# A change to a kernel

A Trainium2 kernel in Tile. Each change is traced through the code before it is run; then its result is given, and at the end why.

## The inputs

The reference program's inputs, by name, type and shape:

~~~text
x: float32 [16, 128, 1024]
ctx_4096: float32 [16, 128, 1024]
g_xattn: float32 [1]
g_ffn: float32 [1]
L0_xattn_Wq: float32 [1024, 1024]
L0_xattn_Wk: float32 [1024, 256]
L0_xattn_Wv: float32 [1024, 256]
L0_xattn_Wo: float32 [1024, 1024]
L0_ffn_W_gate: float32 [2752, 1024]
L0_ffn_W_up: float32 [2752, 1024]
L0_ffn_W_down: float32 [1024, 2752]
~~~

## The kernel

This version passes the check below.

~~~python
import math
from contextlib import ExitStack
import concourse.bass as bass
import concourse.tile as tile
from concourse import bass_isa, mybir
from concourse._compat import with_exitstack
from concourse.bass import ts
from concourse.masks import make_identity
F32 = mybir.dt.float32
F32R = mybir.dt.float32r
AF = mybir.ActivationFunctionType
ALU = mybir.AluOpType
PSUM = bass.MemoryType.PSUM
DRAM = bass.MemoryType.DRAM
P = 128
NTOK = 2048
D = 1024
KT = D // P
FF = 2752
NFT = 22
KV = 8
G = 4
HD = 32
TB = 512
ONES = 16
VW = 2 * HD + ONES
NBLK = NTOK // TB
BPB = TB // P
EPS = 1e-5
SCALE = 1.0 / math.sqrt(HD)
KQ = KT // 2
NGRP = NTOK // (2 * TB)
CHUNKS = (range(0, 8), range(8, 16), range(16, 22))
BANK = {1: "x", 2: "y", 3: "z", 4: "x", 5: "z", 6: "x", 7: "x"}
ORDER = (1, 5, 6, 2, 7, 3, 4)
QUARTERS = ("m6", "m7", "m3", "m4")
MOST, REST, ALL = slice(0, TB // 2), slice(TB // 2, TB), slice(0, TB)
FIRST = ((1, ALL), (2, ALL), (6, MOST), (5, MOST), (7, MOST), (5, REST), (6, REST), (7, REST), (3, ALL), (4, ALL))
LEAD = 20
RATE = 0.99
@with_exitstack
def flamingo_kernel(ctx: ExitStack, tc: tile.TileContext, x, ctxt, gx, gf, wqkv, wo, wgu, wd, out):
    nc = tc.nc
    def pool(name, side=None, space=None):
        kw = {"name": name, "bufs": 1}
        if side:
            kw["side"] = side
        if space:
            kw["space"] = space
        return tc.tile_pool(**kw)
    cst = ctx.enter_context(pool("cst", "left"))
    dr = ctx.enter_context(pool("dr", None, DRAM))
    mA = ctx.enter_context(pool("mA", "right"))
    fx = ctx.enter_context(pool("fx", "right"))
    ident = cst.tile([P, P], F32, name="ident")
    make_identity(nc, ident)
    mhalf = cst.tile([P, 1], F32, name="mhalf")
    nc.gpsimd.memset(mhalf, -0.5)
    gate = cst.tile([P, 2], F32, name="gate")
    nc.sync.dma_start(gate[:, 0:1], gx.partition_broadcast(P))
    nc.sync.dma_start(gate[:, 1:2], gf.partition_broadcast(P))
    tg = cst.tile([P, 3], F32, name="tg")
    nc.scalar.activation(tg[:, 0:2], gate, AF.Tanh)
    nc.vector.tensor_scalar(tg[:, 2:3], tg[:, 1:2], -1.0, None, ALU.mult)
    qd, kd, vd = ([None] * NBLK for _ in range(3))
    for t in range(NBLK):
        qd[t] = dr.tile([KV // 2, 2, HD, 2 * G, TB], F32, name=f"qd{t}")
        kd[t] = dr.tile([2, HD, KV, TB], F32, name=f"kd{t}")
        vd[t] = dr.tile([TB, KV * VW], F32, name=f"vd{t}")
    od, rd, x1d = ([None] * (NTOK // P) for _ in range(3))
    for b in range(NTOK // P):
        od[b] = dr.tile([KV, VW, G, P], F32, name=f"od{b}")
        rd[b] = dr.tile([KV, G, P], F32, name=f"rd{b}")
        x1d[b] = dr.tile([P, D], F32, name=f"x1d{b}")
    hd = [[dr.tile([BPB, P, len(c), 2 * P], F32, name=f"hd{i}{g}") for g in range(NGRP)] for i, c in enumerate(CHUNKS)]
    def f32(a):
        return a.bitcast(F32)
    def split(h, l, src):
        nc.scalar.copy(h, src)
        nc.vector.tensor_tensor(l, src, f32(h), ALU.subtract)
    def mm3(ps, lh, ll, rh, rl, first, last):
        nc.tensor.matmul(ps, lh, rh, start=first, stop=False)
        nc.tensor.matmul(ps, lh, rl, start=False, stop=False)
        nc.tensor.matmul(ps, ll, rh, start=False, stop=last)
    def moments(st, i, half):
        if st is None:
            st = cst.tile([P, 2, 6], F32, name="bst", tag="bst", bufs=2)
        nc.vector.bn_stats(st[:, i, :], half)
        return st
    rs_ = cst.tile([P, NTOK // P], F32, name="rs_")
    nb_ = cst.tile([P, NTOK // P], F32, name="nb_")
    def layernorm(st, b):
        mv = cst.tile([P, 2], F32, name="mv", tag="mv", bufs=2)
        nc.vector.bn_aggr(mv, st)
        ve = cst.tile([P, 1], F32, name="ve", tag="ve", bufs=2)
        nc.vector.tensor_scalar(ve, mv[:, 1:2], EPS, None, ALU.add)
        nm = cst.tile([P, 1], F32, name="nm", tag="nm", bufs=2)
        nc.vector.tensor_scalar(nm, mv[:, 0:1], -1.0, None, ALU.mult)
        rs, nb = rs_[:, b : b + 1], nb_[:, b : b + 1]
        nc.gpsimd.tensor_tensor(rs, ve, mhalf, ALU.pow)
        nc.gpsimd.tensor_tensor(nb, nm, rs, ALU.mult)
        return rs, nb
    def projections(pp, ps_, quarters, hooks):
        seq = [(g, u) for g in range(NGRP) for u in (8, 9, 10, 11, *range(8))]
        ready, at, raws = [], [0], {}
        def room():
            return pp.tile([P, D], F32, name="raw4", tag="raw4", bufs=4)
        def bank():
            return ps_.tile([P, TB], F32, name="mm", tag="mm", bufs=4)
        def wload(i):
            if i < len(seq):
                raws[i] = room()
                nc.sync.dma_start(raws[i], wqkv[seq[i][1]])
        def wsplit():
            i = at[0]
            if i < len(seq):
                wh = pp.tile([P, D], F32R, name="wh", tag="wh", bufs=2)
                wl = pp.tile([P, D], F32R, name="wl", tag="wl", bufs=2)
                split(wh, wl, raws.pop(i))
                ready.append((wh, wl))
                at[0] += 1
                wload(i + 1)
        ctx_, craws = {}, {}
        def ctx_load(g, i):
            if g < NGRP and i < 2 * KQ:
                a, k = divmod(i, KQ)
                craws[i] = room()
                nc.sync.dma_start(
                    craws[i].rearrange("p (k t) -> p k t", k=2),
                    ctxt[ts(k, 2 * P), ts(2 * g + a, TB)].rearrange("(k p) t -> p k t", p=P),
                )
        def ctx_split(g, i):
            if g < NGRP:
                a, k = divmod(i, KQ)
                if k % 2 == 0:
                    n = QUARTERS[2 * a + k // 2]
                    ctx_[g, a, k // 2] = mA.tile([P, 2, KQ, TB], F32R, name=n, tag=n)
                c = ctx_[g, a, k // 2]
                s = slice(2 * (k % 2), 2 * (k % 2) + 2)
                split(c[:, 0, s], c[:, 1, s], craws.pop(i).rearrange("p (k t) -> p k t", k=2))
        xs, xn = {}, {}
        def xn_room():
            e = [
                fx.tile([P, KQ, TB], F32R, name="raw", tag="raw", bufs=2),
                fx.tile([P, KQ, TB], F32R, name="raw", tag="raw", bufs=2),
                fx.tile([P, KQ, TB], F32R, name="sum", tag="sum"),
                fx.tile([P, KQ, TB], F32R, name="sta", tag="sta"),
            ]
            o = [pp.tile([P, KQ, TB], F32R, name=f"xn{i}", tag=f"xn{i}") for i in range(4)]
            return [[z[0:2], z[2:4]] for z in (e, o)]
        def x_load(b):
            xs[b] = room()
            nc.sync.dma_start(xs[b], x[ts(b, P), :])
        def stats(b):
            st = moments(None, 0, xs[b][:, :512])
            layernorm(moments(st, 1, xs[b][:, 512:]), b)
        def normed(b):
            nc.vector.tensor_scalar(xs[b], xs[b], rs_[:, b : b + 1], nb_[:, b : b + 1], ALU.mult, ALU.add)
        def transposed(b):
            x_ = xs.pop(b)
            hl = xn[b // (2 * BPB)][b // BPB % 2]
            for h in range(2):
                pt = bank().rearrange("p (i t) -> p i t", t=P)
                for i in range(4):
                    nc.tensor.transpose(pt[:, i, :], x_[:, ts(4 * h + i, P)], ident)
                split(hl[0][h][:, :, ts(b % BPB, P)], hl[1][h][:, :, ts(b % BPB, P)], pt)
        def evacuate(ps, dst):
            e = pp.tile([P, 2, TB], F32R, name="e", tag="e", bufs=2)
            split(e[:, 0, :], e[:, 1, :], ps)
            nc.sync.dma_start(dst.rearrange("s d h t -> (d h) s t"), f32(e))
        vts = []
        for i in range(2):
            vts.append(pp.tile([P, KV, VW], F32R, name=f"vt{i}"))
            one = cst.tile([P, 1], F32, name=f"one{i}")
            nc.gpsimd.memset(one, 1.0)
            nc.gpsimd.tensor_copy(vts[i][:, :, HD : HD + ONES], one.unsqueeze(2).to_broadcast([P, KV, ONES]))
        def wo_load(i):
            z, k = i // 2, 2 * (i % 2)
            r = KQ * (z % 2) + k
            craws[i] = room()
            nc.sync.dma_start(
                craws[i].rearrange("p (k t) -> p k t", k=2), wo[r : r + 2, :, ts(z // 2, TB)].rearrange("k p d -> p k d")
            )
        def wo_split(i):
            z, k = i // 2, 2 * (i % 2)
            n = QUARTERS[z]
            if k == 0:
                quarters[n] = mA.tile([P, 2, KQ, TB], F32R, name=n, tag=n)
            m = quarters[n]
            split(m[:, 0, k : k + 2], m[:, 1, k : k + 2], craws.pop(i).rearrange("p (k t) -> p k t", k=2))
        todo = {}
        def at_step(g, q, *fns):
            todo.setdefault((g, q), []).extend(fns)
        def step(g, q):
            for fn in todo.pop((g, q), []):
                fn()
        n = 2 * BPB
        QS = 16
        for g in range(NGRP):
            first = g == 0
            for q in (0, 6, 8, 14, 16, 22, 24, 30, 32, 38, 40, 46):
                at_step(g, q, wsplit)
            for b in range(n):
                i = g * n + b
                if first:
                    q = (8, 9, 11, 12, 14, 15, 17, 18)[b]
                    at_step(g, q, lambda i=i: (stats(i), normed(i)))
                    at_step(g, q + 1, lambda i=i: transposed(i))
                    if b + 2 < n:
                        at_step(g, q + 1, lambda i=i: x_load(i + 2))
                else:
                    q = 2 * b
                    at_step(g, q, lambda i=i: normed(i))
                    at_step(g, q + 1, lambda i=i: transposed(i))
                    if b + 2 < n:
                        at_step(g, q + 1, lambda i=i: x_load(i + 2))
            if first:
                for b in range(n):
                    at_step(g, QS + b // 2 * 2 + 2 + b % 2, lambda b=n + b: x_load(b))
                    at_step(g, QS + b // 2 * 2 + 4 + b % 2, lambda b=n + b: (stats(b), xs.pop(b)))
                for i in range(n):
                    at_step(g, QS + 12 + 2 * i, lambda i=i: ctx_load(1, i))
                    at_step(g, QS + 14 + 2 * i if i < n - 1 else QS + 27, lambda i=i: ctx_split(1, i))
                for b in range(2):
                    at_step(g, QS + 30 + b, lambda b=n + b: x_load(b))
            else:
                for i in range(n):
                    at_step(g, QS - 1 + 2 * i, lambda i=i: wo_load(i))
                    at_step(g, QS + 1 + 2 * i, lambda i=i: wo_split(i))
                for q, fns in hooks.items():
                    at_step(g, QS + q, *fns)
        wload(0)
        for i in range(2):
            ctx_load(0, i)
        wsplit()
        for i in range(n):
            ctx_split(0, i)
            ctx_load(0, i + 2)
            if i == n - 3:
                x_load(0)
                x_load(1)
        for g in range(NGRP):
            xn[g] = xn_room()
            q = 0
            wk = []
            for a in range(2):
                for f in range(2):
                    if a == 0:
                        wk.append(ready.pop(0))
                    wh, wl = wk[f]
                    ps = bank()
                    for k in range(KT):
                        if k % 4 == 0:
                            step(g, q)
                            q += 1
                        c = ctx_[g, a, k // 4]
                        mm3(
                            ps, wh[:, ts(k, P)], wl[:, ts(k, P)], c[:, 0, k % 4], c[:, 1, k % 4], k == 0, k == KT - 1
                        )
                        if k == 3:
                            yield
                    evacuate(ps, kd[2 * g + a][:, ts(f, HD // 2)])
                    yield
            wv = []
            for a in range(2):
                acc = [bank() for _ in range(2)]
                acc = [acc[b // 2][:, ts(b % 2, 256)] for b in range(BPB)]
                for h in range(2):
                    if a == 0:
                        wv.append(ready.pop(0))
                    wh, wl = wv[h]
                    c = ctx_[g, a, h]
                    for b in range(BPB):
                        if b % 2 == 0:
                            step(g, q)
                            q += 1
                        for k in range(KQ):
                            s = ts(k, 256)
                            mm3(
                                acc[b], c[:, 0, k, ts(b, P)], c[:, 1, k, ts(b, P)], wh[:, s], wl[:, s],
                                h == k == b % 2 == 0, h == 1 and k == KQ - 1 and b % 2 == 1,
                            )
                        if b % 2:
                            if h == 1:
                                for i in (b - 1, b):
                                    vt = vts[i % 2]
                                    pv = acc[i].rearrange("p (h d) -> p h d", d=HD)
                                    split(vt[:, :, HD + ONES :], vt[:, :, :HD], pv)
                                    nc.sync.dma_start(
                                        vd[2 * g + a][ts(i, P), :], f32(vt).rearrange("p h d -> p (h d)")
                                    )
                            yield
            use = {}
            order = [(f + d, a) for f in (0, 2, 4, 6) for a in range(2) for d in range(2)]
            for f, a in order:
                if f not in use:
                    use[f] = ready.pop(0)
                wh, wl = use[f]
                xh, xl = xn[g][a]
                ps = bank()
                for k in range(KT):
                    h, kk = divmod(k, 4)
                    if kk == 0:
                        step(g, q)
                        q += 1
                    mm3(ps, wh[:, ts(k, P)], wl[:, ts(k, P)], xh[h][:, kk], xl[h][:, kk], k == 0, k == KT - 1)
                    if k == 3:
                        yield
                evacuate(ps, qd[2 * g + a][f // 2, :, ts(f % 2, HD // 2)])
                yield
    def attention(ap, ps_, cells, gap, lags, npr, nq, nb):
        units = [(m, j) for m in range(len(cells)) for j in range(2)]
        ks, vs, qs, ss, pr, mx, ph, pl, po = ({} for _ in range(9))
        done = {}
        later = {}
        def load_k(m):
            if m < len(cells):
                t, c, b = cells[m]
                bt = ts(b, P)
                ks[m] = ap.tile([96, 2, P], F32R, name="ks", tag="ks", bufs=2)
                h = slice(2 * c, 2 * c + 2)
                nc.sync.dma_start(f32(ks[m][:HD]), kd[t][0, :, h, bt])
                nc.sync.dma_start(f32(ks[m][HD:]), kd[t].rearrange("s d h t -> (s d) h t")[:, h, bt])
        def load_v(m):
            if m < len(cells):
                t, c, b = cells[m]
                vs[m] = ap.tile([P, 2, VW], F32R, name="vta", tag="vta", bufs=2)
                nc.sync.dma_start(
                    f32(vs[m]).rearrange("p h d -> p (h d)"), vd[t][ts(b, P), 2 * c * VW : (2 * c + 2) * VW]
                )
        def load_q(n):
            if n < len(units):
                m, j = units[n]
                t, c, b = cells[m]
                qs[n] = ap.tile([96, G, P], F32R, name="qs", tag="qs", bufs=nq)
                src = qd[t][c, :, :, ts(j, G), ts(b, P)]
                nc.sync.dma_start(f32(qs[n][: 2 * HD]), src.rearrange("s d h t -> (s d) h t"))
                nc.sync.dma_start(f32(qs[n][2 * HD :]), src[0])
        def scores(n):
            m, j = units[n]
            ss[n] = ps_.tile([P, TB], F32, name="sc", tag="sc", bufs=nb)
            nc.tensor.matmul(ss[n], ks[m][:, j, :], qs.pop(n), start=True, stop=True)
            load_q(n + nq)
            if j == 1:
                ks.pop(m)
                load_k(m + 2)
        def take(n):
            pr[n] = ap.tile([P, TB], F32, name="pr", tag="pr", bufs=npr)
            nc.scalar.copy(pr[n], ss.pop(n))
            mx[n] = ap.tile([P, TB], F32, name="mx", tag="mx")
            nc.gpsimd.partition_all_reduce(mx[n], pr[n], P, bass_isa.ReduceOp.max)
        def shift(n):
            nc.vector.tensor_tensor(pr[n], pr[n], mx.pop(n), ALU.subtract)
        def expo(n):
            nc.scalar.activation(pr[n], pr[n], AF.Exp, scale=SCALE)
            ph[n] = ap.tile([P, TB], F32R, name="ph", tag="ph", bufs=2)
            nc.scalar.copy(ph[n], pr[n])
        def rest(n):
            pl[n] = ap.tile([P, TB], F32R, name="pl", tag="pl", bufs=2)
            nc.vector.tensor_tensor(pl[n], pr.pop(n), f32(ph[n]), ALU.subtract)
        def gather(n):
            m, j = units[n]
            po[n] = ps_.tile([P, TB], F32, name="av", tag="av", bufs=nb)
            nc.tensor.matmul(po[n][:VW], vs[m][:, j, :], ph.pop(n), start=True, stop=False)
            nc.tensor.matmul(po[n][:VW], vs[m][:, j, :], pl.pop(n), start=False, stop=True)
            if j == 1:
                vs.pop(m)
                load_v(m + 2)
        def leave(n, i):
            m, j = units[n]
            t, c, b = cells[m]
            os_ = ap.tile([VW, G, P], F32, name="os", tag="os", bufs=2)
            copy = nc.vector.tensor_copy if gap == 1 and n % 2 else nc.scalar.copy
            copy(os_.rearrange("p g t -> p (g t)"), po.pop(n)[:VW])
            bb, k = t * BPB + b, 2 * c + j
            nc.sync.dma_start(od[bb][2 * (k % 4) + k // 4], os_)
            done[bb] = done.get(bb, 0) + 1
            if done[bb] == KV:
                rc = ap.tile([P, 32], F32, name="rc", tag="rc", bufs=2)
                def fetch():
                    nc.sync.dma_start(rc, od[bb][:, HD].rearrange("k g (r x) -> k (g r) x", x=32))
                def invert():
                    nc.vector.reciprocal(rc, rc)
                    nc.sync.dma_start(rd[bb].rearrange("k g (r x) -> (k g r) x", x=32), rc)
                later.setdefault(i + gap, []).append(fetch)
                later.setdefault(i + 4 * gap, []).append(invert)
        for n in range(nq):
            if n < 2:
                load_k(n)
            load_q(n)
        for m in range(2):
            load_v(m)
        for _ in range(4):
            yield
        n_units = len(units)
        steps = dict(zip((scores, take, shift, expo, rest, gather, leave), lags))
        order = (gather, scores, take, shift, expo, rest, leave) if gap == 1 else (rest, shift, scores, take, gather, leave, expo)
        last = (n_units - 1) * gap + max(lags)
        i = 0
        while i <= last or later:
            for fn in later.pop(i, []):
                fn()
            for fn in order:
                n = i - steps[fn]
                if n >= 0 and n % gap == 0 and n // gap < n_units:
                    n //= gap
                    if fn is leave:
                        leave(n, i)
                    else:
                        fn(n)
            yield
            i += 1
    fp = mB = psB = None
    def stile(i):
        n = "abc"[i]
        return (fx if i == 0 else fp).tile([P, 2, 2, KQ, P], F32R, name=f"st{n}", tag=f"st{n}")
    class Outer:
        def __init__(self, g):
            self.g = g
            self.raw, self.rr, self.o, self.xr, self.st = ({} for _ in range(5))
        def load(self, i):
            if i >= 2 * BPB:
                return
            b = self.g * 2 * BPB + i
            raw = fx.tile([P, 2, KV, P], F32, name="raw", tag="raw", bufs=2)
            src = od[b].rearrange("(k z) d g t -> z k d (g t)", z=2)
            for i_, d in enumerate((slice(HD + ONES, VW), slice(0, HD))):
                for z in range(2):
                    nc.sync.dma_start(raw[:, i_, ts(z, G)].rearrange("p g t -> p (g t)"), src[z, :, d])
            rr = fx.tile([P, 2, KV, P], F32, name="sum", tag="sum")[:, 0]
            for k in range(KV // 2):
                row = rd[b][2 * k : 2 * k + 2].rearrange("z g t -> (z g t)")
                nc.sync.dma_start(rr[ts(k, HD)].rearrange("p h t -> p (h t)"), row.partition_broadcast(HD))
            self.raw[i], self.rr[i] = raw, rr
        def rows(self, i):
            if i >= 2 * BPB:
                return
            b = self.g * 2 * BPB + i
            self.xr[i] = []
            for j in range(2):
                c = fp.tile([P, TB], F32, name="c", tag="c", bufs=5)
                nc.sync.dma_start(c, x[ts(b, P), ts(j, TB)])
                self.xr[i].append(c)
        def norm(self, i):
            raw = self.raw[i]
            nc.vector.tensor_tensor(raw[:, 0], raw[:, 0], raw[:, 1], ALU.add)
            nc.vector.tensor_tensor(raw[:, 0], raw[:, 0], self.rr.pop(i), ALU.mult)
        def part(self, i):
            raw = self.raw.pop(i)
            o = stile((i + 1) % 3 if i else 0)
            split(o[:, 0].rearrange("p h k t -> p (h k) t"), o[:, 1].rearrange("p h k t -> p (h k) t"), raw[:, 0])
            self.o[i] = o
        def product(self, i, cb, j, before=(None, None)):
            o = self.o[i]
            ps = psB.tile([P, TB], F32, name=f"b{'xz'[j]}", tag=f"b{'xz'[j]}", bufs=2)
            for h in range(2):
                if before[h]:
                    before[h]()
                w = cb[QUARTERS[2 * j + h]]
                for k in range(KQ):
                    mm3(ps, o[:, 0, h, k], o[:, 1, h, k], w[:, 0, k], w[:, 1, k], h == k == 0, h == 1 and k == KQ - 1)
            s = self.xr[i][j]
            nc.vector.scalar_tensor_tensor(s, ps, tg[:, 0:1], s, ALU.mult, ALU.add)
            b = self.g * 2 * BPB + i
            nc.sync.dma_start(x1d[b][:, ts(j, TB)], s)
            self.st[i] = moments(self.st.get(i), j, s)
        def second(self, i, meanwhile=None):
            rs, nb = layernorm(self.st.pop(i), self.g * 2 * BPB + i)
            z = fp.tile([P, 2, TB], F32, name="std", tag="std")
            if meanwhile:
                meanwhile()
            for j in range(2):
                nc.scalar.activation(z[:, j], self.xr[i][j], AF.Identity, bias=nb, scale=rs)
            self.xr[i] = z
        def transposed(self, i, mq):
            z = self.xr.pop(i)
            for q in range(2):
                pt = psB.tile([P, 4, P], F32, name=f"b{'yz'[q]}", tag=f"b{'yz'[q]}", bufs=2)
                for k in range(4):
                    nc.tensor.transpose(pt[:, k, :], z[:, q, ts(k, P)], ident)
                nc.scalar.copy(mq[q, i // BPB][:, :, ts(i % BPB, P)], pt)
    def still(raw, n, eng):
        sb = {}
        a = [[raw[:, i, j] for j in range(2)] for i in range(2)]
        s_ = fx.tile([P, 4, KQ, P], F32, name="sum", tag="sum")
        s1, s2, s3, s4 = (s_[:, i, :n] for i in (1, 0, 2, 3))
        sub, tt = ALU.subtract, eng.tensor_tensor
        def pair(i, names, src):
            k = len(names)
            c = stile(i) if i < 3 else fp.tile([P, 2, 1, KQ, P], F32R, name="std", tag="std")
            split(c[:, 0, :k, :n], c[:, 1, :k, :n], src)
            for i, name in enumerate(names):
                sb[name] = c[:, :, i]
        def first():
            tt(s1, a[1][0], a[1][1], sub)
            tt(s2, s1, a[0][0], sub)
            pair(0, (1, 2), raw[:, 0])
        def second():
            tt(s3, a[0][0], a[1][0], sub)
            tt(s4, a[0][1], s2, ALU.add)
            pair(1, (6, 5), s_[:, 0:2, :n])
        def third():
            pair(2, (7, 3), s_[:, 2:4, :n])
        def fourth():
            pair(3, (4,), raw[:, 1, 1:2])
        return sb, [first, second, third, fourth]
    def product(ps, st, mv, n, start, cols):
        for k in range(n):
            lh, ll, rh, rl = st[:, 0, k], st[:, 1, k], mv[:, 0, k, cols], mv[:, 1, k, cols]
            for i, (l_, r_) in enumerate(((lh, rh), (lh, rl), (ll, rh))):
                nc.tensor.matmul(
                    ps, l_, r_, start=start and k == i == 0, stop=k == n - 1 and i == 2, skip_group_check=not start
                )
    def mtile(name):
        return (mA if name in QUARTERS else mB).tile([P, 2, KQ, TB], F32R, name=name, tag=name)
    class Gated:
        def __init__(self, g, f):
            self.g, self.f, self.n = g, f, KQ
            self.after, self.before = {}, []
        def load(self):
            self.raw = fx.tile([P, 2, 2, KQ, P], F32, name="raw", tag="raw", bufs=2)
            nc.sync.dma_start(self.raw.rearrange("p m h k f -> p m (h k f)"), wgu[self.f].rearrange("m p c -> p m c"))
        def sums(self):
            busy = self.g == 0 or self.f < 2
            return still(self.raw, KQ, nc.vector if busy else nc.gpsimd)
        def begin(self):
            self.c = {}
        def room(self, i):
            self.c[i] = fp.tile([P, TB], F32, name="c", tag="c", bufs=5)
            return self.c[i]
        def store(self, src, half):
            c, i = next((c, self.f - r[0]) for c, r in enumerate(CHUNKS) if self.f in r)
            dst = hd[c][self.g][2 * half : 2 * half + 2, :, i].rearrange("b p t -> p b t")
            nc.sync.dma_start(dst, src.rearrange("p (b t) -> p b t", b=2))
        def done(self, p, ps, cols):
            c = self.c
            tt = nc.vector.tensor_tensor
            if p in (1, 5, 6):
                i = {1: 1, 5: 3, 6: 2}[p]
                if cols in (ALL, MOST):
                    self.room(i)
                nc.scalar.copy(c[i][:, cols], ps)
            elif p == 2:
                tt(c[1], ps, c[1], ALU.add)
            elif p == 7:
                tt(c[3][:, cols], c[3][:, cols], ps, ALU.subtract)
            elif p == 3:
                tt(c[2], ps, c[2], ALU.subtract)
                nc.scalar.activation(c[1], c[1], AF.Silu)
                nc.scalar.activation(c[2], c[2], AF.Silu)
                tt(c[2], c[2], c[3], ALU.mult)
                self.store(c[2], 1)
            else:
                tt(c[1], ps, c[1], ALU.mult)
                self.store(c[1], 0)
    class Down:
        PLACE = {1: (0, 0), 2: (0, 0), 5: (1, 1), 6: (0, 1), 7: (1, 1), 3: (0, 1), 4: (1, 0)}
        FIRST, LAST = (1, 5, 6, 4), (2, 7, 3, 4)
        MINUS = (6, 7)
        def __init__(self, c, p):
            self.c, self.p, self.n = c, p, len(CHUNKS[c]) // 2
            self.after, self.before = {}, []
            self.y = {}
        def load(self):
            self.raw = fx.tile([P, 2 * self.n, 2 * P], F32, name="raw", tag="raw", bufs=2)
            nc.sync.dma_start(self.raw, hd[self.c][self.p // BPB][self.p % BPB])
        def sums(self):
            near = self.p < 2
            return still(
                self.raw.rearrange("p (h k) (m t) -> p m h k t", h=2, m=2), self.n, nc.vector if near else nc.gpsimd
            )
        def row(self, p):
            m, j = self.PLACE[p]
            return 2 * self.p + m, ts(j, TB)
        def fetch(self, p):
            b, cols = self.row(p)
            self.y[self.PLACE[p]] = y = fp.tile([P, TB], F32, name="c", tag="c", bufs=5)
            nc.scalar.dma_start(y, x1d[b][:, cols])
        def begin(self):
            pass
        def done(self, p, ps, _):
            y = self.y[self.PLACE[p]]
            g = tg[:, 2:3] if p in self.MINUS else tg[:, 1:2]
            nc.vector.scalar_tensor_tensor(y, ps, g, y, ALU.mult, ALU.add)
            if p in self.LAST:
                b, cols = self.row(p)
                nc.sync.dma_start(out[ts(b, P), cols] if self.c == len(CHUNKS) - 1 else x1d[b][:, cols], y)
    def run(units, cb, ready, steps):
        fetches = [(u, p) for u in units for p in ORDER if isinstance(u, Down) and p in Down.FIRST]
        slot = {(id(u), p): 7 * i + k for i, u in enumerate(units) for k, p in enumerate(ORDER)}
        for i, u in enumerate(units):
            for fn in u.before:
                fn()
            sb, own = ready, steps
            nxt = units[i + 1] if i + 1 < len(units) else None
            ready, steps = nxt.sums() if nxt else (None, [])
            if i + 2 < len(units):
                units[i + 2].load()
            u.begin()
            bank = {}
            for k, (p, cols) in enumerate(FIRST if i == 0 else [(p, ALL) for p in ORDER]):
                z = BANK[p]
                while fetches and slot[id(fetches[0][0]), fetches[0][1]] <= 7 * i + k + 2:
                    v, q = fetches.pop(0)
                    v.fetch(q)
                fresh = z not in bank
                if fresh:
                    bank[z] = psB.tile([P, TB], F32, name=f"b{z}", tag=f"b{z}", bufs=2)
                product(bank[z][:, cols], sb[p], cb[f"m{p}"], u.n, fresh, cols)
                u.done(p, bank[z][:, cols], cols)
                for fn in u.after.get(k if i == 0 else p, []):
                    fn()
                if own:
                    own.pop(0)()
                elif k in ((4, 7, 8, 9) if i == 0 else (3, 4, 5, 6)) and steps:
                    steps.pop(0)()
                yield
        run.left = ready, steps
    def casts(cb, n):
        def cast(name, src, k=slice(0, KQ), cols=slice(0, TB)):
            if name not in cb or cb[name] is None:
                cb[name] = mtile(name)
            c = cb[name]
            kk = slice(k.start, min(k.stop, n))
            split(c[:, 0, kk, cols], c[:, 1, kk, cols], src[:, kk, cols])
        return cast
    def quarter(mq, i, dtype=F32):
        n = f"q{i // 2}{i % 2}"
        return mq.tile([P, KQ, TB], dtype, name=n, tag=n)
    def premake(units, mq, n, src, made):
        a = []
        def start():
            a.append(quarter(mq, 0))
            nc.sync.dma_start(a[0][:, :n], src(0, 0))
        def add(h, j):
            nc.gpsimd.dma_start(a[0][:, :n], src(h, j), accum_op=ALU.add)
        def keep(name, i, j):
            h, l = quarter(mq, i, F32R), quarter(mq, j, F32R)
            split(h[:, :n], l[:, :n], a[0][:, :n])
            made[name] = dr.tile([P, 2, n, TB], F32, name=name + "d", tag=f"{name}d{made['c']}")
            for k, z in enumerate((h, l)):
                nc.sync.dma_start(made[name][:, k], f32(z[:, :n]))
        units[0].before.append(start)
        units[1].before.append(lambda: add(0, 1))
        units[2].before.append(lambda: add(1, 1))
        units[3].after[1] = [lambda: keep("m6", 1, 2)]
        units[4].before.append(lambda: add(1, 0))
        units[5].after[1] = [lambda: keep("m4", 3, 1)]
    def swap(cb, units, mq, n, src, made):
        q = {}
        def load(i, h, j):
            q[i] = quarter(mq, i)
            nc.sync.dma_start(q[i][:, :n], src(h, j))
        def prefetch():
            load(0, 0, 0)
            load(1, 0, 0)
            load(2, 1, 0)
            load(3, 0, 1)
        def add():
            nc.gpsimd.dma_start(q[1][:, :n], src(0, 1), accum_op=ALU.add)
            nc.gpsimd.dma_start(q[3][:, :n], src(1, 1), accum_op=ALU.add)
        def make(name, i):
            cb[name] = None
            casts(cb, n)(name, q[i])
        def bring(name):
            m = cb[name] = mtile(name)
            nc.sync.dma_start(f32(m[:, :, :n]), made[name])
        units[-3].before.append(prefetch)
        units[-2].before.append(add)
        u = units[-1]
        u.after[1] = [lambda: (make("m1", 0), load(0, 1, 1))]
        u.after[5] = [lambda: make("m5", 1)]
        u.after[6] = [lambda: bring("m6")]
        u.after[2] = [lambda: make("m2", 2)]
        u.after[7] = [lambda: make("m7", 3)]
        u.after[3] = [lambda: make("m3", 0)]
        u.after[4] = [lambda: bring("m4")]
    def outer(g, cb, mq, o, units):
        cast = casts(cb, KQ)
        n = 2 * BPB
        q = {}
        def sums(i):
            cols = slice((i % BPB) * P, (i % BPB + 1) * P)
            if i < BPB:
                cast("m1", q[0, 0], cols=cols)
                cast("m2", q[1, 0], cols=cols)
                return
            a, b, c, d = (q[h, j][:, :, cols] for h, j in ((0, 0), (1, 0), (0, 1), (1, 1)))
            add(a, c)
            if i == n - 1:
                cast("m5", q[0, 0], cols=REST)
            add(c, d)
            if i < n - 2:
                cast("m5", q[0, 0], cols=cols)
                add(a, d)
                add(b, a)
        def add(x_, y):
            nc.vector.tensor_tensor(x_, x_, y, ALU.add)
        four = {"m6": (0, 0), "m7": (0, 1), "m3": (1, 1), "m4": (1, 0)}
        def late(name, cols):
            if cols is not REST:
                cb[name] = None
            cast(name, q[four[name]], cols=cols)
        def last(h, j):
            return q[h, j][:, :, REST]
        o.norm(1)
        o.part(1)
        o.load(2)
        for i in range(n):
            if i + 1 < n:
                o.rows(i + 1)
            if i == n - 2:
                ready, steps = units[0].sums()
            if i >= n - 2:
                steps.pop(0)()
            o.product(i, cb, 0)
            if i == 0:
                pool_ = mq()
                for h in range(2):
                    for j in range(2):
                        q[h, j] = pool_.tile([P, KQ, TB], F32, name=f"q{h}{j}", tag=f"q{h}{j}")
                o.product(i, cb, 1)
            elif i < n - 1:
                o.product(i, cb, 1, (None, lambda: o.transposed(i - 1, q)))
            else:
                o.product(i, cb, 1, (lambda: late("m6", MOST), lambda: o.transposed(i - 1, q)))
            if i < n - 1:
                o.second(i)
                if i + 2 < n:
                    o.norm(i + 2)
                    o.part(i + 2)
                if i:
                    sums(i - 1)
                if i + 3 < n:
                    o.load(i + 3)
                else:
                    units[i + 3 - n].load()
            else:
                o.second(i, lambda: (sums(i - 1), late("m7", MOST)))
        after = units[0].after
        after[1] = [lambda: (o.transposed(n - 1, q), sums(n - 1))]
        after[3] = [lambda: (add(last(0, 0), last(1, 1)), late("m6", REST))]
        after[4] = [lambda: (late("m7", REST), add(last(1, 0), last(0, 0)))]
        after[5] = [lambda: late("m3", ALL)]
        after[6] = [lambda: late("m4", ALL)]
        yield from run(units, cb, ready, steps)
    with ExitStack() as body:
        body.enter_context(tc.manual_schedule())
        cb = {}
        o = Outer(0)
        hooks = {
            26: [lambda: o.load(0)],
            29: [lambda: o.norm(0), lambda: o.part(0), lambda: o.load(1)],
        }
        with (
            pool("att", "left") as att,
            pool("pp", "right") as pp,
            pool("psP", None, PSUM) as psP,
        ):
            pairs = [(t, b) for t in range(2) for b in range(BPB)]
            cells = [(t, c, b) for c in range(2) for t, b in pairs] + [(t, c, b) for t, b in pairs for c in range(2, 4)]
            follow = attention(att, psP, cells, 1, (0, 1, 2, 3, 4, 5, 6), 4, 3, 2)
            due = -LEAD * RATE
            for _ in projections(pp, psP, cb, hooks):
                due += RATE
                while due >= 1:
                    next(follow, None)
                    due -= 1
            for _ in follow:
                pass
        mB = body.enter_context(pool("mB", "right"))
        fp = body.enter_context(pool("fp", "right"))
        psB = body.enter_context(pool("psB", None, PSUM))
        groups = [[Gated(g, f) for f in range(NFT)] for g in range(NGRP)]
        downs = [[Down(c, p) for p in range(NTOK // (2 * P))] for c in range(len(CHUNKS))]
        tail = groups[1] + sum(downs, [])
        for a, b in zip(tail, tail[1:]):
            a.follow = b
        with pool("mq", "left") as mq:
            o.rows(0)
            host = outer(0, cb, lambda: mq, o, groups[0])
            for _ in range(7):
                next(host)
        o = Outer(1)
        with pool("att", "left") as att, pool("psC", None, PSUM) as psC:
            cells = [(t, c, b) for t in (2, 3) for b in range(BPB) for c in range(KV // 2)]
            follow = attention(att, psC, cells, 2, (0, 0, 1, 2, 3, 5, 5), 4, 3, 1)
            for _ in range(len(FIRST) + 7 * (NFT - 3) + 3 - 7):
                next(follow, None)
                next(host)
            for _ in follow:
                pass
        mq = body.enter_context(pool("mq", "left"))
        w = {}
        def fill(z):
            w[z] = quarter(mq, z)
            src = wo[KQ * (z % 2) : KQ * (z % 2) + KQ, :, ts(z // 2, TB)]
            nc.sync.dma_start(w[z], src.rearrange("k p d -> p k d"))
        def turn(z):
            cb[QUARTERS[z]] = None
            casts(cb, KQ)(QUARTERS[z], w[z])
        for z in range(4):
            fill(z)
        u = groups[0][-1]
        u.before.append(lambda: (o.rows(0), o.load(0)))
        u.after[5] = [lambda: o.norm(0)]
        u.after[6] = [lambda: turn(0)]
        u.after[2] = [lambda: (o.part(0), o.load(1))]
        u.after[7] = [lambda: turn(1)]
        u.after[3] = [lambda: turn(2)]
        u.after[4] = [lambda: turn(3)]
        for _ in host:
            pass
        for name in ("m1", "m2", "m5"):
            cb[name] = None
        def part(c):
            def src(h, j):
                n = len(CHUNKS[c]) // 2
                r = CHUNKS[c][0] * P + h * n * P
                return wd[r : r + n * P, ts(j, TB)].rearrange("(k p) d -> p k d", p=P)
            return src
        before = (groups[1], *downs)
        for c in range(len(CHUNKS)):
            n, made = len(CHUNKS[c]) // 2, {"c": c}
            premake(groups[1][1 + 6 * c :], mq, n, part(c), made)
            swap(cb, before[c], mq, n, part(c), made)
        for _ in outer(1, cb, lambda: mq, o, tail):
            pass
def kernel(**inputs):
    import numpy as np
    import concourse.bacc as bacc
    from concourse.bass_utils import run_bass_kernel_spmd as run
    c = np.ascontiguousarray
    w = {k[3:]: np.asarray(v) for k, v in inputs.items() if k.startswith("L0_")}
    def units(a):
        return c(a.reshape(KT, P, -1, P).transpose(2, 1, 0, 3).reshape(-1, P, D))
    def heads(a):
        return c(a.reshape(D, -1, 8, HD).transpose(0, 1, 3, 2).reshape(D, -1))
    def padded(a):
        return np.concatenate([a, np.zeros((NFT * P - FF, D), np.float32)])
    gu = np.stack([units(c(padded(w[k]).T)) for k in ("ffn_W_gate", "ffn_W_up")], axis=1)
    wv = w["xattn_Wv"].reshape(2, 4, P, 256).transpose(0, 2, 1, 3).reshape(2, P, D)
    arrays = {
        "in_x": c(np.asarray(inputs["x"]).reshape(NTOK, D)),
        "in_ctxt": c(np.asarray(inputs["ctx_4096"]).reshape(NTOK, D).T),
        "in_gx": c(np.asarray(inputs["g_xattn"]).reshape(1)),
        "in_gf": c(np.asarray(inputs["g_ffn"]).reshape(1)),
        "in_wqkv": np.concatenate([units(heads(w["xattn_Wq"])), units(heads(w["xattn_Wk"])), wv]),
        "in_wo": c(w["xattn_Wo"].reshape(2, KV // 2, G, HD, D).transpose(0, 2, 1, 3, 4).reshape(KV, P, D)),
        "in_wgu": gu,
        "in_wd": padded(c(w["ffn_W_down"].T)),
    }
    nc = bacc.Bacc("TRN2", target_bir_lowering=False, num_devices=1)
    args = [nc.dram_tensor(k, a.shape, mybir.dt.from_np(a.dtype), kind="ExternalInput").ap() for k, a in arrays.items()]
    args.append(nc.dram_tensor("out_x", (NTOK, D), F32, kind="ExternalOutput").ap())
    with tile.TileContext(nc, schedule_with_timeline_sim=True) as tc:
        flamingo_kernel(tc, *args)
    r = run(nc, [arrays], core_ids=[0])
    return r.results[0]["out_x"].reshape(16, P, D)
~~~

## The check

Each version is built for the chip and then run in the instruction-level simulator with its race detector on. The run must end, and the outputs must be finite and agree with the reference within bounds. A version can fail by a data race, a semaphore race, a deadlock, NaN or inf, wrong values, a read of memory that it has not written, or a refusal by the build. The simulator fills memory that was never written with NaN and refuses most reads of bytes that still belong to an earlier tile. Tile gives a tile its slot at its first write; tiles of one tag take their slots in the order in which the code first writes them, while other ready work may be reordered; a deadlock over slots is found when the kernel is built. The race detector takes semaphore waits and drains, with what follows from them, as order. Queue order serves between TensorE's matmuls and transposes, except in the row-tile case below; on another engine it does not order a compute instruction's write after an earlier compute instruction's read, whatever the distance. It also counts as data races, when nothing orders them, two engines on one PSUM bank and 32-partition quadrant, reads included; two matmuls from different row tiles of one tiling mode into one bank and quadrant; and two Pool instructions in which different Q7 cores both read or both write the same 16 partitions, the cores being counted from each operand's start partition. A wait on an engine's compute instruction covers its earlier compute instructions. Most reads of SBUF or PSUM bytes last written under another tensor's name are refused, padding included.

## Change 1, to the kernel above

~~~diff
--- before.py
+++ after.py
@@ -36,8 +36,8 @@
 QUARTERS = ("m6", "m7", "m3", "m4")
 MOST, REST, ALL = slice(0, TB // 2), slice(TB // 2, TB), slice(0, TB)
 FIRST = ((1, ALL), (2, ALL), (6, MOST), (5, MOST), (7, MOST), (5, REST), (6, REST), (7, REST), (3, ALL), (4, ALL))
-LEAD = 20
-RATE = 0.99
+LEAD = 24
+RATE = 1.04
 @with_exitstack
 def flamingo_kernel(ctx: ExitStack, tc: tile.TileContext, x, ctxt, gx, gf, wqkv, wo, wgu, wd, out):
     nc = tc.nc
@@ -57,11 +57,12 @@
     mhalf = cst.tile([P, 1], F32, name="mhalf")
     nc.gpsimd.memset(mhalf, -0.5)
     gate = cst.tile([P, 2], F32, name="gate")
-    nc.sync.dma_start(gate[:, 0:1], gx.partition_broadcast(P))
-    nc.sync.dma_start(gate[:, 1:2], gf.partition_broadcast(P))
+    nc.scalar.dma_start(gate[:, 0:1], gx.partition_broadcast(P))
+    nc.scalar.dma_start(gate[:, 1:2], gf.partition_broadcast(P))
     tg = cst.tile([P, 3], F32, name="tg")
-    nc.scalar.activation(tg[:, 0:2], gate, AF.Tanh)
-    nc.vector.tensor_scalar(tg[:, 2:3], tg[:, 1:2], -1.0, None, ALU.mult)
+    def gates():
+        nc.scalar.activation(tg[:, 0:2], gate, AF.Tanh)
+        nc.vector.tensor_scalar(tg[:, 2:3], tg[:, 1:2], -1.0, None, ALU.mult)
     qd, kd, vd = ([None] * NBLK for _ in range(3))
     for t in range(NBLK):
         qd[t] = dr.tile([KV // 2, 2, HD, 2 * G, TB], F32, name=f"qd{t}")
@@ -100,31 +101,39 @@
         nc.gpsimd.tensor_tensor(rs, ve, mhalf, ALU.pow)
         nc.gpsimd.tensor_tensor(nb, nm, rs, ALU.mult)
         return rs, nb
-    def projections(pp, ps_, quarters, hooks):
+    def projections(pp, early, ps_, quarters, hooks):
         seq = [(g, u) for g in range(NGRP) for u in (8, 9, 10, 11, *range(8))]
         ready, at, raws = [], [0], {}
-        def room():
+        def room(g=1):
+            if g == 0:
+                return early.tile([P, D], F32, name="first", tag="first", bufs=8)
             return pp.tile([P, D], F32, name="raw4", tag="raw4", bufs=4)
         def bank():
             return ps_.tile([P, TB], F32, name="mm", tag="mm", bufs=4)
+        def pieces(i):
+            return (slice(0, D // 2), slice(D // 2, D)) if i == 0 else (slice(0, D),)
         def wload(i):
             if i < len(seq):
                 raws[i] = room()
-                nc.sync.dma_start(raws[i], wqkv[seq[i][1]])
+                for s in pieces(i):
+                    nc.sync.dma_start(raws[i][:, s], wqkv[seq[i][1]][:, s])
         def wsplit():
             i = at[0]
             if i < len(seq):
                 wh = pp.tile([P, D], F32R, name="wh", tag="wh", bufs=2)
                 wl = pp.tile([P, D], F32R, name="wl", tag="wl", bufs=2)
-                split(wh, wl, raws.pop(i))
+                for s in pieces(i):
+                    split(wh[:, s], wl[:, s], raws[i][:, s])
+                raws.pop(i)
                 ready.append((wh, wl))
                 at[0] += 1
-                wload(i + 1)
+                if i >= 3:
+                    wload(i + 1)
         ctx_, craws = {}, {}
         def ctx_load(g, i):
             if g < NGRP and i < 2 * KQ:
                 a, k = divmod(i, KQ)
-                craws[i] = room()
+                craws[i] = room(g)
                 nc.sync.dma_start(
                     craws[i].rearrange("p (k t) -> p k t", k=2),
                     ctxt[ts(k, 2 * P), ts(2 * g + a, TB)].rearrange("(k p) t -> p k t", p=P),
@@ -148,8 +157,8 @@
             ]
             o = [pp.tile([P, KQ, TB], F32R, name=f"xn{i}", tag=f"xn{i}") for i in range(4)]
             return [[z[0:2], z[2:4]] for z in (e, o)]
-        def x_load(b):
-            xs[b] = room()
+        def x_load(b, g=0):
+            xs[b] = room(g)
             nc.sync.dma_start(xs[b], x[ts(b, P), :])
         def stats(b):
             st = moments(None, 0, xs[b][:, :512])
@@ -196,49 +205,52 @@
                 fn()
         n = 2 * BPB
         QS = 16
+        T0 = (11, 12, 13, 14, 16, 17, 18, 19)
         for g in range(NGRP):
-            first = g == 0
             for q in (0, 6, 8, 14, 16, 22, 24, 30, 32, 38, 40, 46):
                 at_step(g, q, wsplit)
-            for b in range(n):
-                i = g * n + b
-                if first:
-                    q = (8, 9, 11, 12, 14, 15, 17, 18)[b]
-                    at_step(g, q, lambda i=i: (stats(i), normed(i)))
-                    at_step(g, q + 1, lambda i=i: transposed(i))
-                    if b + 2 < n:
-                        at_step(g, q + 1, lambda i=i: x_load(i + 2))
+            for i in range(n):
+                b = g * n + i
+                if g == 0:
+                    q = T0[i]
+                    at_step(0, q - 3, lambda b=b: stats(b))
+                    at_step(0, q - 1, lambda b=b: normed(b))
+                    at_step(0, q, lambda b=b: transposed(b), lambda b=b: x_load(n + b))
+                    at_step(0, q + 4, lambda b=b: (stats(n + b), xs.pop(n + b)))
                 else:
-                    q = 2 * b
-                    at_step(g, q, lambda i=i: normed(i))
-                    at_step(g, q + 1, lambda i=i: transposed(i))
-                    if b + 2 < n:
-                        at_step(g, q + 1, lambda i=i: x_load(i + 2))
-            if first:
-                for b in range(n):
-                    at_step(g, QS + b // 2 * 2 + 2 + b % 2, lambda b=n + b: x_load(b))
-                    at_step(g, QS + b // 2 * 2 + 4 + b % 2, lambda b=n + b: (stats(b), xs.pop(b)))
+                    q = 2 * i + 2
+                    at_step(1, q - 2, lambda b=b: normed(b))
+                    at_step(1, q, lambda b=b: transposed(b))
+                    if i + 3 < n:
+                        at_step(1, q, lambda b=b: x_load(b + 3, 1))
+            if g == 0:
+                at_step(0, 5, gates)
                 for i in range(n):
-                    at_step(g, QS + 12 + 2 * i, lambda i=i: ctx_load(1, i))
-                    at_step(g, QS + 14 + 2 * i if i < n - 1 else QS + 27, lambda i=i: ctx_split(1, i))
-                for b in range(2):
-                    at_step(g, QS + 30 + b, lambda b=n + b: x_load(b))
+                    at_step(0, QS + 12 + 2 * i, lambda i=i: ctx_load(1, i))
+                    at_step(0, QS + 14 + 2 * i if i < n - 1 else QS + 27, lambda i=i: ctx_split(1, i))
+                for i in range(3):
+                    at_step(0, QS + 29 + i, lambda b=n + i: x_load(b, 1))
             else:
                 for i in range(n):
-                    at_step(g, QS - 1 + 2 * i, lambda i=i: wo_load(i))
-                    at_step(g, QS + 1 + 2 * i, lambda i=i: wo_split(i))
+                    at_step(1, QS - 1 + 2 * i, lambda i=i: wo_load(i))
+                    at_step(1, QS + 1 + 2 * i, lambda i=i: wo_split(i))
                 for q, fns in hooks.items():
-                    at_step(g, QS + q, *fns)
+                    at_step(1, QS + q, *fns)
         wload(0)
-        for i in range(2):
+        for i in range(KQ):
             ctx_load(0, i)
+        wload(1)
+        for i in range(KQ, n):
+            ctx_load(0, i)
+        wload(2)
+        wload(3)
         wsplit()
-        for i in range(n):
+        for i in range(KQ):
             ctx_split(0, i)
-            ctx_load(0, i + 2)
-            if i == n - 3:
-                x_load(0)
-                x_load(1)
+        for b in range(KQ):
+            x_load(b)
+        for i in range(KQ, n):
+            at_step(0, i - KQ + 1, lambda i=i: ctx_split(0, i), lambda i=i: x_load(i))
         for g in range(NGRP):
             xn[g] = xn_room()
             q = 0
@@ -752,22 +764,23 @@
             26: [lambda: o.load(0)],
             29: [lambda: o.norm(0), lambda: o.part(0), lambda: o.load(1)],
         }
-        with (
-            pool("att", "left") as att,
-            pool("pp", "right") as pp,
-            pool("psP", None, PSUM) as psP,
-        ):
+        with pool("pp", "right") as pp, pool("psP", None, PSUM) as psP:
             pairs = [(t, b) for t in range(2) for b in range(BPB)]
             cells = [(t, c, b) for c in range(2) for t, b in pairs] + [(t, c, b) for t, b in pairs for c in range(2, 4)]
-            follow = attention(att, psP, cells, 1, (0, 1, 2, 3, 4, 5, 6), 4, 3, 2)
-            due = -LEAD * RATE
-            for _ in projections(pp, psP, cb, hooks):
-                due += RATE
-                while due >= 1:
-                    next(follow, None)
-                    due -= 1
-            for _ in follow:
-                pass
+            with pool("early", "left") as early:
+                host = projections(pp, early, psP, cb, hooks)
+                for _ in range(LEAD):
+                    next(host)
+            with pool("att", "left") as att:
+                follow = attention(att, psP, cells, 1, (0, 1, 2, 3, 4, 5, 6), 4, 3, 2)
+                due = 0
+                for _ in host:
+                    due += RATE
+                    while due >= 1:
+                        next(follow, None)
+                        due -= 1
+                for _ in follow:
+                    pass
         mB = body.enter_context(pool("mB", "right"))
         fp = body.enter_context(pool("fp", "right"))
         psB = body.enter_context(pool("psB", None, PSUM))
~~~

### Trace

1. Hunks in order.
- `LEAD`/`RATE`: 20/0.99 become 24/1.04, which changes the pacing of `attention` against `projections`.
- Gate: both `gate` DMAs move to the ACT queue. The tanh and the negation move into `gates()`.
- `room(g)`: group 0 uses pool `early`, tag `first`, 8 slots. `raw4` stays at 4 slots.
- `pieces`/`wload`/`wsplit`: weight 0 moves in halves, and reload starts only at i >= 3.
- `ctx_load`, `x_load`: these pass g.
- Step tables: `T0`, three x tiles ahead in group 1, and `gates` at step 5.
- Prologue: 4 weights and 8 context loads go first. Splits 4..7 and x 4..7 go to steps 1..4.
- Driver: `early` is on the left for 24 yields, then `att` is on the left.

2. Does any `early` allocation fall after the pool closes? Each group has 4 K units x 2, 8 V steps and 16 Q units x 2, so 48 steps, with one yield after each. The 24th `next(host)` stops after step 23, past the evacuation of Q unit (1, 1). Calls with g = 0 are the prologue, steps 1..4, and `x_load(n + b)` at `T0`, at most 19. The last reader is `stats(n + b)` at 19 + 4 = 23. Later calls, such as `ctx_load(1, i)` from step 28 and `x_load(b, 1)` at 45, 46, 47, are all in `raw4`. It closes on 23 being the last step inside.

3. Slots of `first`. Context 0..7 take all 8. `ctx_split` 0..3 precede x 0..3, and at step 1 `ctx_split(0, 4)` precedes `x_load(4)`, likewise up to 7 at step 4. Step 11: `transposed(0)` then `x_load(8)`; step 16: `transposed(4)` then `x_load(12)`; step 19: `transposed(7)` then `x_load(15)`. Every new tile follows the last access of the tile it displaces, so a sync DMA waits only on earlier instructions. No cycle arises.

4. Are the x values ready? x0: stats 8, normed 10, transposed 11. x4: 13, 15, 16. x7: 16, 18, 19, loaded at step 4. Q with a = 0 starts at step 16 and needs x0..3 (done at 14). With a = 1 it starts at 20 and needs x4..7 (done at 19). `stats(8)` is at 15 after its load at 11. Group 1's `normed` reads `rs_` and `nb_` columns 8..15, written by step 23. Closed.

5. Context for a = 1. K reads `ctx_[0,1,0]` after step 4 and `ctx_[0,1,1]` after step 5. Splits 4 and 5 run at steps 1 and 2, splits 6 and 7 at steps 3 and 4. All are written first.

6. Weights. Loads 0..3 fill `raw4`. Split 0 is in the prologue, 1 at step 0, 2 at step 6, 3 at step 8, and the last of these issues load 4 into a freed slot. Split 4 at step 14 issues load 5, and so on. The V pops before steps 8 and 10 find 2 and 3 ready. `wh` for index 2 displaces index 0, last read at step 5, and index 3 displaces index 1, last read at step 7. The two halves of weight 0 cover 0..511 and 512..1023. Nothing is missing.

7. `raw4` late. Context tiles alternate split then load from step 30, and `ctx_split(1, 7)` is at 43. At 45..47 there are three x tiles plus one weight, which is 4. At 46 `wsplit` comes first and its load replaces the weight. In group 1, `transposed(8)` at step 2 precedes `x_load(11, 1)`, and the last, x15, loads at step 10 and is transposed at 16. `wo_load(0)` at 15 sees x15 and one weight. Never above 4.

8. PSUM: `mm` 4, `sc` 2, `av` 2 make 8 banks. At step 11 one V accumulator is live and `transposed(0)` needs two more. At step 12 the transposes are written before the new accumulator, and displaced banks were evacuated by earlier code. At step 14 two accumulators plus two transposes make 4. The Trainium skill says a `first_mm` clears bits only in its own bank, so the open V sums survive.

9. Space, in bytes per partition. mA 65536; fx 16384 + 8192 + 8192 = 32768; pp 16384 + 16384 + 32768 + 8192 + 5120 = 78848; cst about 1120. `att` is 2048 + 1280 + 6144 + 8192 + 2048 + 4096 x 3 + 256 = 32256, and `early` is 8 x 4096 = 32768, 512 more. The total with `early` is 211040. The Trainium skill's SBUF page gives about 208 KiB usable, 212992. The untouched later phase has mA + fx 98304, mB 49152, fp 30720, mq 32768 and cst 1120, or 212064, which is larger. It fits.

10. Does attention read `qd` before it is written in code order? Next number N runs i = N - 5 and loads q unit N - 2. At start, c = 0 for both t is written (steps 16..23), and K and V since step 15. Unit 16 (c = 1, t = 0) is fetched at N = 18, h = 18 host yields later, at yield 42; it was written by yield 28. Unit 34 (c = 3, t = 0) is at N = 36, h = 35, yield 59; it was written by yield 44. Unit 50 (c = 3, t = 1) is later still, written by 48. Closed.

11. Hooks at group 1 steps 42 and 45. Before step 42, 90 yields are done, h = 66, 1.04 x 66 = 68.64, N = 68, i = 63. Block 0's last unit is 35: it leaves at i = 41 and `invert` runs at 45. Block 1's unit 39 leaves at 45 and inverts at 49, before step 45. `od` and `rd` are written in time.

12. Can the `o.load(0)` DMAs block PE? They wait for a `raw` slot and the `sum` slot still read by Q unit (7, 0) in step 42, so anything behind them on sync must not be needed by PE before that. At N = 68 `scores(63)` has been issued, so all q and k loads are in front. One next falls between steps 42 and 43: N = 69, with `gather(59)` needing the bank that `leave(57)` frees. That leave ran at i = 63, and its `os` slot comes from unit 55, whose store is also in front. `gather(59)` reads a `vta` tile loaded earlier. Unit (7, 0)'s own weights were split before. No cycle closes.

13. `early` to `att` address reuse. All `early` tiles have their last access by step 23, so the first `att` DMAs wait on earlier work only. `ks` and `qs` are written on all 96 partitions, `vta` on all, and `os_` and `rc` before they are read. Both pools nest properly on the left.

14. Gate. The two ACT DMAs write separate columns, and `gates()` at step 5 reads them before any use of `tg`, which begins in `Outer.product`. HWDGE from ACT is legal for a plain copy. Closed.

15. The trace finds no fault. The riskiest new access is the first `att` load over `early` bytes, closed by `at_step(0, q + 4, lambda b=b: (stats(n + b), xs.pop(b)))`-style last use at step 23. (The line's actual indices are `n + b` in both places.) Next is the blocked `o.load(0)`, closed by `scores(63)` preceding it. The forecast is a pass.

Verdict before the run: it passes the check (chance of passing: 88 in 100).

### Result

The version passed the check.

## Why change 1 passed

A near version deadlocked:

~~~text
DeadlockException: Deadlock detected!
Tile raw4_1253 (needed by I-1254, InstDMACopy from kernel.py::137) is waiting for a slot of tag 'raw4' (without tag= or offset=, a tile's tag is its name) of pool 'pp' (bufs=4); all of that tag's slots are held by raw4_1052, raw4_1183, raw4_1249, raw4_991.
Tile av_1376 (needed by I-1377, InstMatmult from kernel.py::376) is waiting for a slot of tag 'av' (without tag= or offset=, a tile's tag is its name) of pool 'psP' (bufs=2); all of that tag's slots are held by av_1298, av_1337.
If the tiles on a line above must be live at the same time, raise bufs= for their tag or give some of them another tag.
[cut]
~~~

From that version to this one:

~~~diff
--- before.py
+++ after.py
@@ -39,5 +39,4 @@
 LEAD = 24
 RATE = 1.04
-AHEAD = 4
 @with_exitstack
 def flamingo_kernel(ctx: ExitStack, tc: tile.TileContext, x, ctxt, gx, gf, wqkv, wo, wgu, wd, out):
@@ -129,5 +128,6 @@
                 ready.append((wh, wl))
                 at[0] += 1
-                wload(i + AHEAD)
+                if i >= 3:
+                    wload(i + 1)
         ctx_, craws = {}, {}
         def ctx_load(g, i):
~~~

The risky place is the four-slot tag `raw4`, shared by weights, group 1's context and x tiles, and later the wo tiles. In this version `if i >= 3: wload(i + 1)` leaves just one unsplit weight from the split at step 8 onward. Three slots remain. Each context tile is split before the next is loaded, so the peak is three x tiles plus one weight, first reached at step 47, where the third x tile is loaded.

The near version ran `wload(i + AHEAD)` with `AHEAD = 4`. After each split the code has four weights outstanding, the whole tag, yet `ctx_load(1, i)` starts at step 28. Its message names `raw4_1253`, wanted by the `InstDMACopy` at kernel.py::137. Counting down from the second hunk, that is the `nc.sync.dma_start` of `ctx_load`.

The second line shows a gather waiting for an `av` bank. Likely chain: the copy of `leave` queues on ACT behind the `ctx_split` that needs the blocked load, so `leave` cannot free banks. TensorE then stops at the gather before the reads that would release `wh`/`wl` for the next weight split. Which loads the four holders are is not printed.

The deciding rule comes from the check's text and the message: tiles of one tag take slots in code order, and a cycle over them fails the build.

On a chip. No chip run of this version is shown, and a pass in the simulator leaves that open.

The trace in hindsight. The forecast was right. Step 7 decided it, with step 6: one weight ahead, context split before load, and "three x tiles plus one weight, which is 4". Recounting gives the same peak.

Step 15 misquotes the last `early` use as "xs.pop(b)"; the code has `xs.pop(n + b)`, as its own parenthesis admits. 24 yields, N = 68 with i = 63, and 211040 and 212064 bytes all recount.

The pass settles for the simulator the change from `early` to `att`, the SBUF fit and the sync queue around `o.load(0)`. No step rested on left-out lines.

To carry over. When a prefetch distance changes on a tag shared with other loads, count the outstanding tiles at every step against `bufs`, and look at which stores queue behind a load that must wait for a slot.
